# A change to a kernel

A Trainium2 kernel in raw Bass. Each change is traced through the code before it is run; then its result is given, and at the end why.

## The inputs

From the reference program:

~~~python
kernel_name = 'mk_decoder_preln_d1_seqx_r4_4030d6'
~~~

The reference program's inputs, by name, type and shape:

~~~text
x: float32 [8, 512, 256]
ctx_1024: float32 [8, 64, 256]
L0_attn_W_in: float32 [1024, 256]
L0_attn_conv_w: float32 [512, 1, 4]
L0_attn_conv_b: float32 [512]
L0_attn_W_x: float32 [96, 512]
L0_attn_W_dt: float32 [512, 64]
L0_attn_b_dt: float32 [512]
L0_attn_A_log: float32 [512, 16]
L0_attn_D_skip: float32 [512]
L0_attn_W_out: float32 [256, 512]
L0_xattn_Wq: float32 [256, 256]
L0_xattn_bq: float32 [256]
L0_xattn_Wk: float32 [256, 256]
L0_xattn_bk: float32 [256]
L0_xattn_Wv: float32 [256, 256]
L0_xattn_bv: float32 [256]
L0_xattn_Wo: float32 [256, 256]
L0_xattn_bo: float32 [256]
L0_ffn_Wfc_s: float32 [256, 1024]
L0_ffn_bfc_s: float32 [1024]
L0_ffn_Wproj_s: float32 [1024, 256]
L0_ffn_bproj_s: float32 [256]
L0_ffn_Wr: float32 [256, 8]
L0_ffn_Wfc: float32 [8, 256, 1024]
L0_ffn_bfc: float32 [8, 1024]
L0_ffn_Wproj: float32 [8, 1024, 256]
L0_ffn_bproj: float32 [8, 256]
~~~

## The kernel

This version passes the check below. Parts that the changes do not touch are left out, as marked.

~~~python
def build(nc, d):
    import concourse.bass as bass
    from concourse import mybir
    from contextlib import ExitStack
    BF16 = mybir.dt.bfloat16
    F32, F32R, I32 = mybir.dt.float32, mybir.dt.float32r, mybir.dt.int32
    ALU = mybir.AluOpType
    ACT = mybir.ActivationFunctionType
    AX = mybir.AxisListType.X
    P = 128
    B, L, D = d["x"].shape
    N = B * L
    TILES, TB = N // P, L // P
    KD = D // P
    S = d["ctxT"].shape[2] // B
    EI, NS = d["A_log"].shape
    KE = EI // P
    R = d["W_dtT"].shape[0]
    H = 16
    DK = D // H
    HH = H // KD
    NP = H // 2
    PW = 2 * DK
# ... lines 24 to 31 left out
    SCALE = DK ** -0.5
# ... lines 33 to 35 left out
    with ctx:
        class Place:
            def __init__(self, at):
                self.at = at
            def __call__(self, name, shape, dt=F32):
                held = 4
                for n in shape[1:]:
                    held *= n
                t = nc.alloc_sbuf_tensor_at(name, list(shape), dt, offset=self.at)
                self.at += -(-held // 64) * 64
                return t
        sb = Place(-(-nc.sbuf_base // 64) * 64)
        X = sb("X", [P, TILES, D])
        ident = sb("ident", [P, P])
# ... lines 50 to 63 left out
        PS = ctx.enter_context(nc.psum_tensor("PS", [P, 8, 512], F32))
        RG = nc.dram_tensor("routed_rows", [E * ROOM, ROW], F32, kind="Internal").ap()
        def phase_sems(c, names):
            return [c.enter_context(nc.semaphore(n)) for n in names.split()]
# ... lines 68 to 71 left out
        def pool_wait(pool, sem, value):
            pool.wait_ge(sem, value)
            pool.sem_inc(pool_waits, 1)
# ... lines 75 to 82 left out
        def norm_rstd(pool, done, before):
            nc.gpsimd.tensor_tensor(vare[:], mv[:, :, 1], eps4, ALU.add).then_inc(done, 1)
            pool_wait(pool, done, before + 1)
            nc.gpsimd.tensor_tensor(rstd[:], vare[:], half4, ALU.pow).then_inc(done, 1)
        def norm_apply(b, eng=nc.vector, part=range(TB)):
            for t in part:
                last = eng.tensor_scalar(hn[:, t, :], X[:, TB * b + t, :], mv[:, t, 0:1], rstd[:, t:t + 1],
                                         ALU.subtract, ALU.mult)
            return last
        def product(out, w, x, first=True, last=True):
            (wh, wl), (xh, xl) = w, x
            nc.tensor.matmul(out, wh, xh, start=first, stop=False)
            nc.tensor.matmul(out, wh, xl, start=False, stop=False)
            return nc.tensor.matmul(out, wl, xh, start=False, stop=last)
        def low(eng, out, whole, high):
            return eng.tensor_tensor(out, whole, high.bitcast(F32), ALU.subtract)
        SLOT = KE * NS // B
        PWB = 4
        prior = sb.at
# ... lines 102 to 105 left out
        sz = Place(prior)("sz", [P, B, KE * L])
        ab = Place(max(sb.at, prior + 4 * B * KE * L))
        causal = ab("causal", [P, HH * S])
        causal16 = ab("causal16", [P, HH * S], BF16)
        ident16 = ab("ident16", [P, P], BF16)
        yD = ab("yD", [P, KE * L])
        hT_at = ab.at
        hT = ab("hT", [P, 2, KD, L])
        wq, wk, wv, wo = (ab(n, [P, KD, D]) for n in ("wq", "wk", "wv", "wo"))
# ... lines 115 to 124 stand in the diff
            win = tmp("win", [P, KD, EI])
            wout_at = tmp.at
            wout = tmp("wout", [P, KE, D])
            kbd_at = tmp.at
            wx = tmp("wx", [P, KE, R + 2 * NS])
# ... lines 130 to 133 left out
            steps = tmp("steps", [P, L - 1])
            onesrow = tmp("onesrow", [P, L])
# ... lines 136 to 140 left out
            pw = tmp("pw", [P, PWB, L - 1])
            kern = tmp("kern", [P, KE, L])
            kbd = Place(kbd_at)("kbd", [P, B, KD, HG * S])
            gh = [Place(hT_at)("gh0", [P, KE * L], F32R), Place(kbd_at + 4 * B * KD * HH * S)("gh1", [P, KE * L], F32R)]
            gl = Place(prior)("gl", [P, B, KE * L], F32R)
            wouts = (Place(win_at)("wouth", [P, KE, D], F32R), Place(wout_at)("woutl", [P, KE, D], F32R))
            x_in = phase_sems(c, " ".join("x_in_%d" % b for b in range(B)))
            hn_ready = phase_sems(c, "hn_ready_by_dve hn_ready_by_pool")
            z_copied = phase_sems(c, "z_copied_by_act z_copied_by_dve")
            (consts_in, w_in, win_in, kv_in, late_in, small_mm, dve_done, act_done, pw_ready, pw_used, s_chain,
             hn_var, hn_rstd, hT_psum, hT_ready, z_psum, sz_ready, w_split, g_high, g_low, yD_ready, g_ready, o_psum,
             x1_ready, k_psum, kT_ready, v_psum, v_ready, vz, k_ready) = phase_sems(c, """consts_in w_in win_in kv_in
                late_in small_mm dve_done act_done pw_ready pw_used s_chain hn_var hn_rstd hT_psum hT_ready
                z_psum sz_ready w_split g_high g_low yD_ready g_ready o_psum x1_ready k_psum kT_ready v_psum
                v_ready vz k_ready""")
            W_IN, KV_IN, LATE_IN = 16 * 6, 16 * 8, 16 * 7
            with nc.Block() as block:
                @block.sync
                def _(sp):
# ... lines 160 to 168 left out
                    for dst, src in ((ident[:], d["ident"]), (small[:], d["small"])):
# ... lines 170 to 175 left out
                    for k in range(KD):
                        for j in range(2):
                            sp.dma_start(ctx2[:, k, :, j, :],
                                         d["ctxT"][k].rearrange("p (b s) -> p b s", s=S)).then_inc(kv_in, 16)
# ... lines 180 to 186 left out
                    for dst, src in ((tri[:], d["tri"]), (causal[:], d["causal"]), (bq[:], d["bq"]),
                                     (bo[:], d["bo"].to_broadcast([P, D]))):
# ... lines 189 to 191 left out
                def _(pe):
# ... lines 193 to 206 left out
                    def transposes(b):
# ... lines 208 to 211 left out
                        for t in range(TB):
                            for k in range(KD):
                                last = nc.tensor.transpose(PS[:, 4 + k, t * P:(t + 1) * P],
                                                           hn[:, t, k * P:(k + 1) * P], ident[:])
# ... lines 216 to 255 left out
                    def out_part(b):
                        pe.wait_ge(g_low, b + 1)
                        for t in range(TB):
                            if t % 2 == 0:
                                pe.wait_ge(x1_ready, 2 * b + t // 2 + 1)
                            for e in range(KE):
                                at = e * L + t * P
                                last = product(PS[:, 6 + t // 2, (t % 2) * D:(t % 2 + 1) * D],
                                               (gh[b % 2][:, at:at + P], gl[:, b, at:at + P]),
                                               [w[:, e, :] for w in wouts], e == 0, e == KE - 1)
                            if t % 2:
                                last.then_inc(o_psum, 1)
# ... lines 268 to 270 left out
                def _(dve):
                    n = [0]
                    def link(ins):
                        n[0] += 1
                        ins.then_inc(s_chain, 1)
                        dve.wait_ge(s_chain, n[0])
# ... lines 277 to 299 left out
                    link(nc.vector.tensor_scalar(na, t_, -1.0, None, ALU.mult))
# ... lines 301 to 307 left out
                    link(nc.vector.tensor_tensor(ln, ln, ex, ALU.mult))
                    link(nc.vector.tensor_scalar(dl[:, 7, :], u, -1.0, 1e-30, ALU.add, ALU.max))
                    link(nc.vector.reciprocal(dl[:, 7, :], dl[:, 7, :]))
                    link(nc.vector.tensor_tensor(ln, ln, dl[:, 7, :], ALU.mult))
                    link(nc.vector.tensor_scalar(na, u, 1.0, None, ALU.is_equal))
                    link(nc.vector.tensor_tensor(na, na, ex, ALU.mult))
# ... lines 314 to 316 left out
                    link(nc.vector.tensor_scalar(rate[:], rate[:], -2.0 ** -40, None, ALU.mult))
                    for k in range(KE):
                        last = nc.vector.tensor_scalar(rate[:, k, :], rate[:, k, :], dlt_[:, k:k + 1],
                                                       None, ALU.mult)
                    link(last)
                    nc.vector.tensor_scalar(rate[:], rate[:], -1e4 * 2.0 ** -40, 2.0 ** 40, ALU.max,
                                            ALU.mult).then_inc(dve_done, 1)
                    link(nc.vector.tensor_tensor(bc[:, 0:NS], bc[:, 0:NS], bc[:, NS:2 * NS], ALU.mult))
                    for k in range(KE):
                        last = nc.vector.tensor_scalar(coef[:, k, :], bc[:, 0:NS], dlt_[:, k:k + 1],
                                                       None, ALU.mult)
# ... lines 328 to 332 left out
                    for i in range(KE * NS):
# ... lines 334 to 346 left out
                        if i % SLOT == SLOT - 1:
                            dve.wait_ge(z_psum, KE * b + KE)
                            nc.vector.tensor_copy(sz[:, b, (KE - 1) * L:], PS[:, KE - 1, :]).then_inc(z_copied[1], 1)
# ... lines 350 to 352 left out
                        nc.vector.scalar_tensor_tensor(
                            kern[:, k, 1:L], pw[:, i % PWB, :], coef[:, k, m:m + 1], kern[:, k, 1:L],
                            ALU.mult, ALU.add).then_inc(pw_used, 1)
                    for k in range(KE):
                        dve.wait_ge(pw_used, KE * (NS - 1) + k + 1)
                        nc.vector.tensor_tensor_scan(yD[:, k * L:(k + 1) * L], onesrow[:], kern[:, k, :],
                                                     dsk[:, k:k + 1], ALU.mult, ALU.add).then_inc(yD_ready, 1)
                    def residual(b):
                        for i in range(2):
                            dve.wait_ge(o_psum, 2 * b + i + 1)
                            xs = X[:, TB * b + 2 * i:TB * b + 2 * i + 2, :].rearrange("p t d -> p (t d)")
                            nc.vector.tensor_tensor(xs, xs, PS[:, 6 + i, :], ALU.add).then_inc(x1_ready, 1)
                    def gate(b):
                        dve.wait_ge(sz_ready, b + 1)
                        nc.vector.tensor_tensor(sz[:, b, :], sz[:, b, :], yD[:], ALU.mult).then_inc(g_ready, 1)
                    dve.wait_ge(late_in, LATE_IN)
                    nc.vector.tensor_copy(causal16[:], causal[:])
                    nc.vector.tensor_copy(ident16[:], ident[:])
# ... lines 371 to 374 left out
                    for b in range(B):
# ... lines 376 to 379 left out
                        if b:
                            residual(b - 1)
# ... lines 382 to 387 left out
                    residual(B - 1)
                    dve.wait_ge(x1_ready, 2 * B + 2)
                @block.scalar
                def _(act):
# ... lines 392 to 397 left out
                    def evac(b):
# ... lines 399 to 401 left out
                        for k in range(KD):
                            nc.scalar.activation(hT[:, b % 2, k, :], PS[:, 4 + k, :], ACT.Copy).then_inc(hT_ready, 1)
                    COPY_AT = (3, 5, 6)
                    def z_copy(b, e):
                        act.wait_ge(z_psum, KE * b + e + 1)
                        nc.scalar.activation(sz[:, b, e * L:(e + 1) * L], PS[:, e, :],
                                             ACT.Copy).then_inc(z_copied[0], 1)
# ... lines 409 to 427 left out
                    def high(b):
                        act.wait_ge(g_ready, b + 1)
                        if b >= 2:
                            act.wait_ge(o_psum, 2 * (b - 1))
                        nc.scalar.activation(gh[b % 2][:], sz[:, b, :], ACT.Copy).then_inc(g_high, 1)
# ... lines 433 to 436 left out
                    nc.scalar.activation(wouts[0][:], wout[:], ACT.Copy).then_inc(w_split, 1)
                    high(0)
                    act.wait_ge(vz, 1)
                    for b in range(B):
                        act.wait_ge(v_psum, 2 * (b // 2) + 2)
                        for h in range(2):
                            rows = slice(h * S, (h + 1) * S)
                            dst = vbd[rows, b, :].rearrange("p (j c) -> p j c", c=PW)[:, :, h * DK:(h + 1) * DK]
                            src = PS[rows, b // 2, (b % 2) * D:(b % 2 + 1) * D].rearrange("p (j c) -> p j c", c=2 * DK)
                            nc.scalar.activation(dst, src[:, :, h * DK:(h + 1) * DK],
                                                 ACT.Copy).then_inc(v_ready, 1)
                    for b in range(1, B):
                        if b < B - 1:
                            silu(b + 1)
                        high(b)
                @block.gpsimd
                def _(pool):
# ... lines 454 to 462 stand in the diff
                        norm_rstd(pool, hn_rstd, 2 * b)
                        pool_wait(pool, hn_rstd, 2 * b + 2)
                        if b:
                            pool_wait(pool, hT_psum, b)
                        norm_apply(b, nc.gpsimd, range(TB // 2, TB)).then_inc(hn_ready[1], 1)
                    pool_wait(pool, yD_ready, KE)
                    for b in range(B):
                        for m in range(KD):
                            dst = kbd[:, b, m, :].rearrange("p (h s) -> p h s", s=S)
                            last = nc.gpsimd.tensor_tensor(
                                dst, kT[:, m, b, :].unsqueeze(1).to_broadcast([P, HG, S]),
                                groupmask.unsqueeze(2).to_broadcast([P, HG, S]), ALU.mult)
                    last.then_inc(k_ready, 1)
                    pool_wait(pool, k_ready, 1)
                    pool_wait(pool, hn_var, B + 1)
                    norm_rstd(pool, hn_rstd, 2 * B)
        with ExitStack() as c:
            tmp = Place(kbd_at + 4 * B * KD * HG * S)
            gap = Place(sb.at)
            old = Place(win_at)
            NG = P // 32
            wqp = [gap("wq" + n, [P, KD, D], F32R) for n in "hl"]
            wop = [gap("wo" + n, [P, KD, D], F32R) for n in "hl"]
            oTp = [gap("oT" + n, [P, KD, L], F32R) for n in "hl"]
            qT = old("qT", [P, 2, KD, L])
            prT = tmp("prT", [P, KD, NG, L])
            oT = tmp("oT", [P, KD, L])
            mxpad = tmp("mxpad", [P, TB, P])
            mxh = tmp("mxh", [P, L], F32R)
# ... lines 492 to 497 stand in the diff
            hTp = [hTp_at("hTb" + n, [P, KD, L], F32R) for n in "hl"]
            lowrow = small[:, 20:21]
# ... lines 500 to 510 stand in the diff
                return range(2 * i, 2 * i + 2)
            with nc.Block() as block:
                @block.sync
                def _(sp):
# ... lines 515 to 519 left out
                def _(pe):
                    def transpose_x(b, i):
                        u = 2 * b + i
                        pe.wait_ge(hn_ready, TB * b + 2 * i + 2)
                        if u:
                            pe.wait_ge(hT_ready, u)
                        for t in pair(i):
                            for k in range(KD):
# ... lines 528 to 542 stand in the diff
                        if i:
                            pe.wait_ge(n_max, i)
                        for m in range(KD):
                            for half in range(2):
                                rows = slice(half * P // 2, (half + 1) * P // 2)
                                at = PS[:, 4 + half, :].rearrange("p (i m n) -> p i m n", i=2, m=KD)[:, :, m, :]
                                last = nc.tensor.matmul(
                                    at, qT[rows, b % 2, m, t * P:(t + 1) * P],
                                    kbd[rows, b, m, :].rearrange("p (i n) -> p i n", i=2),
                                    start=m == 0, stop=t > 0 and m == KD - 1, skip_group_check=True)
                                if t and m == KD - 1:
                                    last.then_inc(n_psum, 1)
                        if t == 0:
                            for half in range(2):
                                nc.tensor.matmul(PS[:, 4 + half, :], ident16[:], causal16[:], start=False, stop=True,
                                                 skip_group_check=True).then_inc(n_psum, 1)
                    def transpose_maxima(b):
                        pe.wait_ge(mx_twice, b + 1)
                        if b > 1:
                            pe.wait_ge(x2_ready, 2 * (b - 1))
                        for t in range(TB):
                            last = nc.tensor.transpose(PS[:, MB, t * P:(t + 1) * P], mxpad[:, t, :], ident[:])
                        last.then_inc(mxT_psum, 1)
                    def key_scores(b, m):
                        pe.wait_ge(mx_ready, b + 1)
# ... lines 568 to 574 stand in the diff
                                             qT[rows, b % 2, m, :], start=True, stop=False, skip_group_check=True)
                        for j in range(NG):
                            rows = slice(32 * j, 32 * j + 32)
                            nc.tensor.matmul(PS[:, j, :], sel[rows, m, :], mxT[rows, :], start=False, stop=False,
                                             skip_group_check=True)
                        for j in range(NG):
                            nc.tensor.matmul(PS[:, j, 0:S], ident16[:], causalT16[:], start=False, stop=True,
                                             skip_group_check=True).then_inc(s_psum, 1)
                    def weigh_values(b):
# ... lines 584 to 596 stand in the diff
                        if u:
                            pe.wait_ge(x2_ready, u)
                        for t in pair(i):
                            for k in range(KD):
                                last = product(PS[:, YB, t % 2 * D:(t % 2 + 1) * D],
                                               [x[:, k, t * P:(t + 1) * P] for x in oTp],
                                               [w[:, k, :] for w in wop], k == 0, k == KD - 1)
                        last.then_inc(y_psum, 1)
# ... lines 605 to 617 stand in the diff
                        ahead, after, behind = b + 1 < B, b + 2 < B, b > 0
                        key_scores(b, 0)
                        if ahead:
                            row_scores(b + 1, 0)
                        if after:
                            transpose_x(b + 2, 0)
                        if behind:
                            project_o(b - 1, 0)
                        if ahead:
                            row_scores(b + 1, 1)
# ... lines 628 to 635 stand in the diff
                            row_scores(b + 1, 3)
# ... lines 637 to 644 stand in the diff
                def _(act):
                    def x_high(b, i):
                        act.wait_ge(hT_psum, 2 * b + i + 1)
                        nc.scalar.activation(hTp[0][:, :, 2 * i * P:2 * (i + 1) * P],
                                             PS[:, XB, :].rearrange("p (k n) -> p k n", k=KD),
                                             ACT.Copy).then_inc(hT_high, 1)
                    def evac_q(b, m):
                        act.wait_ge(q_psum, KD * b + m + 1)
                        nc.scalar.activation(qT[:, b % 2, m, :], PS[:, QB[m], :], ACT.Identity,
                                             bias=bq[:, m:m + 1]).then_inc(qT_ready, 1)
                    def exps(b, m):
                        for j in range(NG):
                            act.wait_ge(s_psum, 2 * NG * b + NG * m + j + 1)
                            nc.scalar.activation(prT[:, m, j, :], PS[:, j, :], ACT.Exp, scale=SCALE).then_inc(p_ready, 1)
# ... lines 659 to 666 stand in the diff
                        x_high(0, i)
                    nc.scalar.activation(wop[0][:], wo[:], ACT.Copy).then_inc(w_high, 1)
                    for m in range(KD):
                        evac_q(0, m)
                    for i in range(2):
# ... lines 672 to 675 left out
                    for b in range(B):
# ... lines 677 to 681 left out
                        if after:
                            x_high(b + 2, 1)
                        if b < 4:
                            if b == 0:
                                act.wait_ge(ws_in, 32)
# ... lines 687 to 697 stand in the diff
                    def rstds(i):
                        pool_wait(pool, hn_var, i + 1)
                        norm_rstd(pool, hn_rstd, 2 * i)
                    def add_bo(b):
                        pool_wait(pool, hn_ready, TB * b + TB)
# ... lines 703 to 706 left out
                    nc.gpsimd.memset(mxpad[:], 0.0).then_inc(mx_zeroed, 1)
                    rstds(1)
                    add_bo(0)
                    for b in range(1, B):
# ... lines 711 to 713 left out
                        if b in (5, 6):
                            if b == 5:
                                pool_wait(pool, ws_high, 4)
                            parts, whole = ((wfs, fcraw), (wps, prraw))[b - 5]
                            low(nc.gpsimd, parts[1][:], whole[:], parts[0][:]).then_inc(ws_low, 1)
                    rstds(B)
                @block.vector
                def _(dve):
                    n = [0]
                    def link(ins):
                        n[0] += 1
                        ins.then_inc(s_chain, 1)
                        dve.wait_ge(s_chain, n[0])
                    def stats_part(b):
                        norm_stats(link, [X[:, TB * b + t, :] for t in range(TB)]).then_inc(hn_var, 1)
                    def apply_part(b, t):
# ... lines 730 to 733 left out
                        nc.vector.tensor_scalar(hn[:, t, :], X[:, j, :], mv[:, t, 0:1], rstd[:, t:t + 1],
                                                ALU.subtract, ALU.mult).then_inc(hn_ready, 1)
                    def x_low(b, i):
                        dve.wait_ge(hT_high, 2 * b + i + 1)
                        cols = slice(2 * i * P, 2 * (i + 1) * P)
                        low(nc.vector, hTp[1][:, :, cols], PS[:, XB, :].rearrange("p (k n) -> p k n", k=KD),
                            hTp[0][:, :, cols]).then_inc(hT_ready, 1)
                    def maxima(b, t):
                        dve.wait_ge(n_psum, 2 * (TB * b + t) + 2)
                        nc.vector.tensor_reduce(mxpad[:, t, :].rearrange("p (j c) -> p j c", j=NG)[:, :, 0:4],
                                                PS[:, 4:6, :].rearrange("p a (h s) -> p (a h) s", s=S),
                                                op=ALU.max, axis=AX).then_inc(n_max, 1)
                    def maxima_twice(b):
                        dve.wait_ge(n_max, TB * b + TB)
                        pad = mxpad[:].rearrange("p t (j c) -> p (t j) c", j=NG)
                        nc.vector.tensor_copy(pad[:, :, 4:8], pad[:, :, 0:4]).then_inc(mx_twice, 1)
                    def maxima_split(b):
# ... lines 751 to 760 stand in the diff
                    def residual(b, i):
                        dve.wait_ge(bo_added, TB * b + 2 * i + 2)
                        dve.wait_ge(y_psum, 2 * b + i + 1)
                        xs = X[:, TB * b + 2 * i:TB * b + 2 * i + 2, :].rearrange("p t d -> p (t d)")
                        nc.vector.tensor_tensor(xs, xs, PS[:, YB, :], ALU.add).then_inc(x2_ready, 1)
# ... lines 766 to 768 left out
                    low(nc.vector, wqp[1][:], wq[:], wqp[0][:]).then_inc(w_split, 1)
# ... lines 770 to 777 left out
                    dve.wait_ge(mx_zeroed, 1)
# ... lines 779 to 789 left out
                    for b in range(B):
                        ahead, after, behind = b + 1 < B, b + 2 < B, b > 0
                        if behind:
# ... lines 793 to 800 left out
                        if behind:
                            residual(b - 1, 0)
                        if b + 3 < B:
                            stats_part(b + 3)
                        if ahead:
# ... lines 806 to 813 stand in the diff
                        if b + 3 < B:
                            for t in range(TB):
                                apply_part(b + 3, t)
                        if b == B - 2:
                            dve.wait_ge(hn_ready, TB * B)
                            dve.wait_ge(x2_ready, 2)
                            norm_stats(link, [X[:, u, :] for u in range(TB)]).then_inc(hn_var, 1)
                        if b == B - 1:
# ... lines 822 to 831 stand in the diff
                        residual(B - 1, i)
                    dve.wait_ge(x2_ready, 2 * B)
        with ExitStack() as c:
            tmp = Place(sb.at)
            wfc = [tmp("wfc" + n, [P, 2, KD, HID], F32R) for n in "hl"]
            wpr = [tmp("wpr" + n, [P, 2, KH, D], F32R) for n in "hl"]
            held_back_at = tmp.at - 4 * KH * D
            bfc = tmp("bfc", [P, E, KH])
            carry = tmp("carry", [P, E])
            (w_in, hn_var, hn_rstd, hn_ready, hT_psum, hT_ready, h_psum, h_ready, y_psum, x3_ready,
             l_psum, l_read, chosen, r_psum, r_read, gates_exp, slots_ready, rows_ready, hn_copied, scattered,
             bias_added, carry_ready, pads_stored, stored, s_chain, pads_zeroed, wr_split, hT_high,
             l_ready, raw_in, e_high, e_low, lT_psum, lT_ready, ends_ready, wr_in) = phase_sems(
# ... lines 845 to 856 left out
            def split_high(par):
                for k in range(KD):
                    nc.scalar.activation(wfc[0][:, par, k], fcraw[:, k], ACT.Copy).then_inc(e_high, 1)
                for k in range(KD):
                    ks = slice(k * KH // KD, (k + 1) * KH // KD)
                    nc.scalar.activation(wpr[0][:, par, ks], prraw[:, ks], ACT.Copy).then_inc(e_high, 1)
            experts_at = tmp.at
            first_rows = Place(experts_at)
            xr = first_rows("xr", [P, 2, ROW])
            x_in, = phase_sems(ctx, "d_x_in")
            rg = RG.rearrange("(n h p) c -> n p h c", h=2, p=P)
            tm = Place(experts_at)
            wr = tm("wr", [P, KD, E])
            lT = tm("lT", [E, L])
            wrp = [tm("wr" + n, [P, KD, E], F32R) for n in "hl"]
            xT_odd = Place(held_back_at)
            xTs = [[tm("xT0" + n, [P, KD, L], F32R) for n in "hl"], [xT_odd("xT1" + n, [P, KD, L], F32R) for n in "hl"]]
            bfs = tm("bfs", [P, KH])
            bps = tm("bps", [P, D])
            act32 = tm("act32", [P, 2, L])
            hid = [tm("hid" + n, [P, KH, L], F32R) for n in "hl"]
# ... lines 878 to 892 left out
            def shared_sync(sp):
                sp.dma_start(wr[:], d["Wr"].rearrange("(k p) e -> p k e", p=P)).then_inc(wr_in, 16)
                for dst, src in ((bfs[:], d["bfc_s"]), (bps[:], d["bproj_s"].to_broadcast([P, D])),
# ... lines 896 to 917 left out
            def shared_tensor(pe, routed_first):
                def transposes(b):
# ... lines 920 to 923 left out
                    for t in range(TB):
                        for k in range(KD):
                            last = nc.tensor.transpose(PS[:, 4 + k, t * P:(t + 1) * P],
                                                       hn[:, t, k * P:(k + 1) * P], ident[:])
                    last.then_inc(hT_psum, 1)
                def up(b, js):
                    for j in js:
                        pe.wait_ge(h_ready, KH * b + j + 1)
                        js = slice(j * P, (j + 1) * P)
                        for k in range(KD):
                            last = product(PS[:, j % 4, :], [w[:, k, js] for w in wfs],
                                           [x[:, k, :] for x in xTs[b % 2]], k == 0, k == KD - 1)
                        last.then_inc(h_psum, 1)
                def logits(b):
                    pe.wait_ge(hT_ready, KD * b + KD)
                    for k in range(KD):
                        last = product(PS[0:E, 4, :], [w[:, k, :] for w in wrp],
                                       [x[:, k, :] for x in xTs[b % 2]], k == 0, k == KD - 1)
                    last.then_inc(lT_psum, 1)
                def transpose_logits(b):
                    pe.wait_ge(lT_ready, b + 1)
                    pe.sem_inc(pe_waits, 1)
                    for t in range(TB):
                        last = nc.tensor.transpose(PS[:, 5, t * E:(t + 1) * E], lT[0:E, t * P:(t + 1) * P],
                                                   ident[0:E, 0:E])
                    last.then_inc(l_psum, 1)
                def ranks(b):
# ... lines 951 to 959 left out
                    last.then_inc(r_psum, 1)
                def down(b, tiles):
                    for t in tiles:
                        if t % 2 == 0:
                            pe.wait_ge(x3_ready, TB * b + t + 2)
                        for j in range(KH):
                            if t == 0:
                                pe.wait_ge(l_ready, KH * b + j + 1 + 2)
                            last = product(PS[:, 6 + t // 2, (t % 2) * D:(t % 2 + 1) * D],
                                           [h[:, j, t * P:(t + 1) * P] for h in hid],
                                           [w[:, j, :] for w in wps], j == 0, j == KH - 1)
                        if t % 2:
                            last.then_inc(y_psum, 1)
                def whole(b, first=2):
# ... lines 974 to 997 left out
                whole(0, 4)
                for b in range(1, B):
                    whole(b)
            def shared_scalar(act):
                def evac(b):
                    act.wait_ge(hT_psum, b + 1)
                    for k in range(KD):
                        nc.scalar.activation(xTs[b % 2][0][:, k, :], PS[:, 4 + k, :], ACT.Copy).then_inc(hT_high, 1)
# ... lines 1006 to 1013 left out
                def copy_rows(b):
                    if b:
                        act.wait_ge(scattered, 16 * 2 * TB * b)
                    nc.scalar.activation(rows[:, :, 0:D], hn[:], ACT.Copy).then_inc(hn_copied, 1)
# ... lines 1018 to 1020 left out
                def evac_logits(b):
                    act.wait_ge(lT_psum, b + 1)
                    nc.scalar.activation(lT[0:E, :], PS[0:E, 4, :], ACT.Copy).then_inc(lT_ready, 1)
                def whole(b, first=2):
# ... lines 1025 to 1044 left out
                whole(0, 4)
                for b in range(1, B):
                    whole(b)
            def shared_gpsimd(pool):
                def rstds(b):
                    pool_wait(pool, hn_var, b + 1)
                    norm_rstd(pool, hn_rstd, 2 * b)
                def add_bias(b):
                    pool_wait(pool, hn_ready, b + 1)
# ... lines 1054 to 1056 left out
                def send_rows(b):
                    pool_wait(pool, slots_ready, b + 1)
                    nc.gpsimd.tensor_copy(rows[:, :, D:ROW], meta[:]).then_inc(rows_ready, 1)
                    nc.gpsimd.tensor_copy(slotc[:], slot[:]).then_inc(rows_ready, 1)
                    pool_wait(pool, rows_ready, 2 * b + 4)
                    pool_wait(pool, hn_copied, b + 1)
# ... lines 1063 to 1067 left out
                pool_wait(pool, w_in, W_IN)
# ... lines 1069 to 1080 left out
                pool_wait(pool, e_low, 2)
                pool_wait(pool, x_in, 16)
                load_weights(pool, 1)
                pool_wait(pool, scattered, 16 * 2 * TB * B)
            def shared_vector(dve, routed_first):
                n = [0]
                def link(ins):
                    n[0] += 1
                    ins.then_inc(s_chain, 1)
                    dve.wait_ge(s_chain, n[0])
# ... lines 1091 to 1100 left out
                def first_of(score, top, choice):
                    link(nc.vector.tensor_reduce(top, score, op=ALU.max, axis=AX))
                    link(nc.vector.tensor_tensor(lg[:, 2, :, :], score,
                                                 top.unsqueeze(2).to_broadcast([P, TB, E]), ALU.is_equal))
                    link(nc.vector.tensor_tensor(lg[:, 2, :, :], lg[:, 2, :, :],
                                                 tiew.unsqueeze(1).to_broadcast([P, TB, E]), ALU.mult))
                    link(nc.vector.tensor_reduce(m4[:, 4, :], lg[:, 2, :, :], op=ALU.max, axis=AX))
                    link(nc.vector.tensor_tensor(choice, lg[:, 2, :, :],
                                                 m4[:, 4, :].unsqueeze(2).to_broadcast([P, TB, E]),
                                                 ALU.is_equal))
                def choose(b):
# ... lines 1112 to 1116 left out
                    link(nc.vector.scalar_tensor_tensor(lg[:, 1, :, :], oh[:, 0, :, :], -BIG, lg[:, 0, :, :],
                                                        ALU.mult, ALU.add))
# ... lines 1119 to 1132 left out
                def place_rows(b):
                    dve.wait_ge(r_psum, b + 1)
                    link(nc.vector.tensor_tensor(pos,
                                                 PS[:, 5, TB * E:2 * TB * E].rearrange("p (t e) -> p t e", e=E),
                                                 carry[:].unsqueeze(1).to_broadcast([P, TB, E]), ALU.add))
                    nc.vector.tensor_tensor(carry[:], carry[:], PS[:, 5, 2 * TB * E:(2 * TB + 1) * E],
                                            ALU.add).then_inc(r_read, 1)
                def place_slots(b, m):
                    if m == 0:
                        dve.wait_ge(rows_ready, 2 * b + 2)
                    link(nc.vector.tensor_tensor(lg[:, 4 + m, :, :], pos, oh[:, m, :, :], ALU.mult))
                    link(nc.vector.tensor_reduce(m4[:, 5 + m, :], lg[:, 4 + m, :, :], op=ALU.add, axis=AX))
                    link(nc.vector.tensor_copy(slot[:, :, m], m4[:, 5 + m, :]))
                def place_gates(b):
                    dve.wait_ge(gates_exp, b + 1)
                    for m, sign in enumerate((0.5, -0.5)):
                        link(nc.vector.tensor_scalar(m4[:, 7, :], m4[:, 3, :], sign, 0.5, ALU.mult, ALU.add))
                        link(nc.vector.tensor_tensor(lg[:, 4 + m, :, :], oh[:, m, :, :],
                                                     m4[:, 7, :].unsqueeze(2).to_broadcast([P, TB, E]),
# ... lines 1152 to 1156 left out
                def residual(b, halves):
                    dve.wait_ge(bias_added, TB * b + TB)
                    for i in halves:
                        dve.wait_ge(y_psum, 2 * b + i + 1)
                        xs = X[:, bass.ds(TB * b + 2 * i, 2), :].rearrange("p t d -> p (t d)")
                        nc.vector.tensor_tensor(xs, xs, PS[:, 6 + i, :], ALU.add).then_inc(x3_ready, 2)
# ... lines 1163 to 1183 left out
                def whole(b, first=2):
# ... lines 1185 to 1232 left out
            def routed_stage():
# ... lines 1234 to 1244 left out
                (x_psum, xT_ready, xr_free, h_psum, h_ready, y_psum, y_read, y_ready, gate_ready,
                 added, y_sent, b_in, xT_high, l_ready, be_ready) = phase_sems(c, """d_x_psum d_xT_ready d_xr_free d_h_psum
# ... lines 1247 to 1290 left out
                def routed_tensor(pe):
                    def one(g, e, par, i):
# ... lines 1293 to 1300 left out
                        for h in range(2):
# ... lines 1302 to 1307 left out
                            last.then_inc(y_psum, 1)
                    every_block(pe, one, lambda pair, e, par: pe.wait_ge(e_low, e * 2 + 2))
                def routed_scalar(act):
                    act.sem_inc(h_ready, HELD)
                    def x_high(g):
                        act.wait_ge(x_psum, g + 1)
                        nc.scalar.activation(xTp[0][:].rearrange("p k n -> p (k n)"), PS[:, 4, :],
                                             ACT.Copy).then_inc(xT_high, 1)
# ... lines 1316 to 1327 left out
                    def head(pair, e, par):
                        nc.scalar.activation(be[:, par, :], bfc[:, bass.ds(e, 1), :].rearrange("p a j -> p (a j)"),
                                             ACT.Copy).then_inc(be_ready, 1)
# ... lines 1331 to 1334 left out
                    nc.scalar.dma_start(bpr[:].rearrange("p e d -> p (e d)"),
                                        d["bproj"].to_broadcast([P, E * D])).then_inc(b_in, 16)
                    every_block(act, gelus, head)
                def routed_gpsimd(pool):
                    pool.sem_inc(y_sent, 1)
                    pool_wait(pool, stored, 16 * B + 16)
                    def send(g, e, par, i):
                        pool_wait(pool, y_ready, g * 2 + 2)
# ... lines 1343 to 1346 left out
                        pool_wait(pool, added, g * 32 + 32)
                        pool.sem_inc(y_sent, 1)
                        with pool.If(i * E + e < E - 2):
                            pool_wait(pool, e_low, e * 2 + 4)
# ... lines 1351 to 1353 left out
                def routed_vector(dve):
                    dve.sem_inc(y_read, 2)
                    def one(g, e, par, i):
# ... lines 1357 to 1371 left out
                        for h in range(2):
                            dve.wait_ge(y_psum, g * 2 + h + 1)
# ... lines 1374 to 1376 left out
                        for h in range(2):
                            dve.wait_ge(y_read, g * 2 + 3 + h)
                            nc.vector.tensor_scalar(y[:, h, :], y[:, h, :], gate[:, h:h + 1], None,
                                                    ALU.mult).then_inc(y_ready, 1)
# ... lines 1381 to 1409 left out
def kernel(x, ctx_1024, L0_attn_W_in, L0_attn_conv_w, L0_attn_conv_b, L0_attn_W_x, L0_attn_W_dt, L0_attn_b_dt,
# ... lines 1411 to 1418 left out
    P = 128
    Bb, L, D = nd(x).shape
    S = nd(ctx_1024).shape[1]
# ... lines 1422 to 1470 left out
~~~

## The check

Each version is built for the chip and then run in the instruction-level simulator with its race detector on. The run must end, and the outputs must be finite and agree with the reference within bounds. A version can fail by a data race, a semaphore race, a deadlock, NaN or inf, wrong values, a read of memory that it has not written, or a refusal by the build. The simulator fills memory that was never written with NaN and refuses most reads of bytes that still belong to an earlier tile. The race detector takes semaphore waits and drains, with what follows from them, as order. Queue order serves between TensorE's matmuls and transposes, except in the row-tile case below; on another engine it does not order a compute instruction's write after an earlier compute instruction's read, whatever the distance. It also counts as data races, when nothing orders them, two engines on one PSUM bank and 32-partition quadrant, reads included; two matmuls from different row tiles of one tiling mode into one bank and quadrant; and two Pool instructions in which different Q7 cores both read or both write the same 16 partitions, the cores being counted from each operand's start partition. A wait on an engine's compute instruction covers its earlier compute instructions. Most reads of SBUF or PSUM bytes last written under another tensor's name are refused, padding included.

## Change 1, to the kernel above

~~~diff
--- before.py
+++ after.py
@@ -115,10 +115,11 @@
         bq, bk = ab("bq", [P, KD]), ab("bk", [P, KD])
         bv = ab("bv", [1, D])
         bo = ab("bo", [P, D])
+        ctx2_at = ab.at
         ctx2 = ab("ctx2", [P, KD, B, 2, S])
         kT = ab("kT", [P, KD, B, S])
         vbd = ab("vbd", [P, B, NP * PW])
-        onesbd = ab("onesbd", [P, PW])
+        onesbd = ab("onesbd", [P, KD, PW])
         with ExitStack() as c:
             tmp = Place(ab.at)
             win_at = tmp.at
@@ -454,9 +455,10 @@
                     nc.gpsimd.memset(vbd[:], 0.0).then_inc(vz, 1)
                     nc.gpsimd.memset(onesbd[:], 0.0).then_inc(vz, 1)
                     pool_wait(pool, vz, 2)
-                    for h in range(2):
-                        nc.gpsimd.memset(onesbd[h * S:(h + 1) * S, h * DK:(h + 1) * DK], 1.0).then_inc(vz, 1)
-                        pool_wait(pool, vz, 3 + h)
+                    for m in range(KD):
+                        for h in range(2):
+                            nc.gpsimd.memset(onesbd[h * S:(h + 1) * S, m, 2 * m + h:2 * m + h + 1], 1.0).then_inc(vz, 1)
+                            pool_wait(pool, vz, 3 + 2 * m + h)
                     pool_wait(pool, consts_in, 32)
                     for b in range(B):
                         pool_wait(pool, hn_var, b + 1)
@@ -492,6 +494,10 @@
             mxT = tmp("mxT", [P, L], F32R)
             selraw = tmp("selraw", [P, KD, P])
             sel = tmp("sel", [P, KD, P], F32R)
+            used = Place(ctx2_at)
+            denT = used("denT", [P, L])
+            rec = used("rec", [P, TB, NG, 4])
+            recs = used("recs", [P, KD, TB, P])
             causalT = tmp("causalT", [P, S])
             causalT16 = tmp("causalT16", [P, S], BF16)
             hTp_at = Place(hT_at)
@@ -500,11 +506,12 @@
             (hn_var, hn_rstd, hn_ready, hT_psum, hT_ready, q_psum, qT_ready, bo_added, n_psum, n_max, mx_twice,
              mxT_psum, mx_high, mx_ready, s_psum, p_ready, o_psum, o_divided, oT_high, oT_ready, y_psum, x2_ready,
              s_chain, ws_in, ws_high, ws_low, hT_high, w_high, w_split, t_in, consts_ready,
-             mx_zeroed) = phase_sems(
+             mx_zeroed, den_psum, den_ready, dT_psum, rec_ready, r_psum, o_copied, recs_ready) = phase_sems(
                 c, """b_hn_var b_hn_rstd b_hn_ready b_hT_psum b_hT_ready b_q_psum b_qT_ready b_bo_added b_n_psum
                 b_n_max b_mx_twice b_mxT_psum b_mx_high b_mx_ready b_s_psum b_p_ready b_o_psum b_o_divided
                 b_oT_high b_oT_ready b_y_psum b_x2_ready b_chain b_ws_in b_ws_high b_ws_low b_hT_high b_w_high
-                b_w_split b_t_in b_consts_ready b_mx_zeroed""")
+                b_w_split b_t_in b_consts_ready b_mx_zeroed b_den_psum
+                b_den_ready b_dT_psum b_rec_ready b_r_psum b_o_copied b_recs_ready""")
             XB, YB, MB = 6, 7, 7
             QB = (6, 4)
             def pair(i):
@@ -528,15 +535,14 @@
                                 last = nc.tensor.transpose(PS[:, XB, (k * 2 + t % 2) * P:(k * 2 + t % 2 + 1) * P],
                                                            hn[:, t, k * P:(k + 1) * P], ident[:])
                         last.then_inc(hT_psum, 1)
-                    def project_q(b):
+                    def project_q(b, m):
                         pe.wait_ge(hT_ready, 2 * b + 2)
                         if b:
                             pe.wait_ge(n_max, TB * b)
-                        for m in range(KD):
-                            for k in range(KD):
-                                last = product(PS[:, QB[m], :], [w[:, k, m * P:(m + 1) * P] for w in wqp],
-                                               [x[:, k, :] for x in hTp], k == 0, k == KD - 1)
-                            last.then_inc(q_psum, 1)
+                        for k in range(KD):
+                            last = product(PS[:, QB[m], :], [w[:, k, m * P:(m + 1) * P] for w in wqp],
+                                           [x[:, k, :] for x in hTp], k == 0, k == KD - 1)
+                        last.then_inc(q_psum, 1)
                     def row_scores(b, t):
                         i = TB * b + t
                         pe.wait_ge(qT_ready, KD * b + KD)
@@ -568,7 +574,7 @@
                         if m:
                             pe.wait_ge(p_ready, 2 * NG * b + NG)
                         elif b:
-                            pe.wait_ge(o_divided, KD * b)
+                            pe.wait_ge(o_divided, b)
                         for j in range(NG):
                             rows = slice(32 * j, 32 * j + 32)
                             nc.tensor.matmul(PS[:, j, :], kbd[rows, b, m, j % 2 * P:(j % 2 + 1) * P],
@@ -584,13 +590,26 @@
                         pe.wait_ge(p_ready, 2 * NG * b + 2 * NG)
                         for m in range(KD):
                             for j in range(NG):
+                                last = nc.tensor.matmul(PS[32 * j:32 * j + 32, 2, :], onesbd[:, m, :], prT[:, m, j, :],
+                                                        start=m == 0, stop=m == KD - 1, skip_group_check=True)
+                        last.then_inc(den_psum, 1)
+                        for m in range(KD):
+                            for j in range(NG):
                                 at = (m * NG + j) * PW
-                                nc.tensor.matmul(PS[32 * j:32 * j + 32, m, :], vbd[:, b, at:at + PW],
-                                                 prT[:, m, j, :], start=True, stop=True, skip_group_check=True)
-                            for j in range(NG):
-                                last = nc.tensor.matmul(PS[32 * j:32 * j + 32, 2 + m, :], onesbd[:],
+                                last = nc.tensor.matmul(PS[32 * j:32 * j + 32, m, :], vbd[:, b, at:at + PW],
                                                         prT[:, m, j, :], start=True, stop=True, skip_group_check=True)
-                            last.then_inc(o_psum, 1)
+                        last.then_inc(o_psum, 1)
+                    def transpose_sums(b):
+                        pe.wait_ge(den_ready, b + 1)
+                        for t in range(TB):
+                            last = nc.tensor.transpose(PS[:, 3, t * P:(t + 1) * P], denT[:, t * P:(t + 1) * P], ident[:])
+                        last.then_inc(dT_psum, 1)
+                    def spread_inverse(b):
+                        for m in range(KD):
+                            pe.wait_ge(recs_ready, KD * b + m + 1)
+                            for t in range(TB):
+                                last = nc.tensor.transpose(PS[:, 2 + m, t * P:(t + 1) * P], recs[:, m, t, :], ident[:])
+                        last.then_inc(r_psum, 1)
                     def project_o(b, i):
                         u = 2 * b + i
                         pe.wait_ge(oT_ready, KD * b + KD)
@@ -605,13 +624,15 @@
                     for i in range(2):
                         transpose_x(0, i)
                     pe.wait_ge(w_split, 1)
-                    project_q(0)
+                    for m in range(KD):
+                        project_q(0, m)
                     for t in range(TB):
                         row_scores(0, t)
                         if t % 2:
                             transpose_x(1, t // 2)
                     transpose_maxima(0)
-                    project_q(1)
+                    for m in range(KD):
+                        project_q(1, m)
                     pe.wait_ge(w_split, 2)
                     pe.wait_ge(consts_ready, 1)
                     for b in range(B):
@@ -628,8 +649,6 @@
                         key_scores(b, 1)
                         if ahead:
                             row_scores(b + 1, 2)
-                        if behind:
-                            project_o(b - 1, 1)
                         if after:
                             transpose_x(b + 2, 1)
                         if ahead:
@@ -637,8 +656,13 @@
                         weigh_values(b)
                         if ahead:
                             transpose_maxima(b + 1)
+                        transpose_sums(b)
                         if after:
-                            project_q(b + 2)
+                            for m in range(KD):
+                                project_q(b + 2, m)
+                        spread_inverse(b)
+                        if behind:
+                            project_o(b - 1, 1)
                     for i in range(2):
                         project_o(B - 1, i)
                 @block.scalar
@@ -659,8 +683,24 @@
                     def maxima_high(b):
                         act.wait_ge(mxT_psum, b + 1)
                         nc.scalar.activation(mxh[:], PS[:, MB, :], ACT.Copy).then_inc(mx_high, 1)
+                    def evac_sums(b):
+                        act.wait_ge(den_psum, b + 1)
+                        nc.scalar.activation(denT[:], PS[:, 2, :], ACT.Copy).then_inc(den_ready, 1)
+                    def evac_o(b):
+                        act.wait_ge(o_psum, b + 1)
+                        if b:
+                            act.wait_ge(oT_ready, KD * b)
+                        nc.scalar.activation(oT[:].rearrange("p m n -> p (m n)"),
+                                             PS[:, 0:2, :].rearrange("p a n -> p (a n)"), ACT.Copy).then_inc(o_copied, 1)
+                    def spread(b, m):
+                        act.wait_ge(rec_ready, b + 1)
+                        nc.scalar.activation(recs[:, m].rearrange("p t (j c d) -> p (t j) c d", j=NG, c=2),
+                                             rec[:].rearrange("p t j c -> p (t j) c")[:, :, 2 * m:2 * m + 2].unsqueeze(3)
+                                             .to_broadcast([P, TB * NG, 2, DK]), ACT.Copy).then_inc(recs_ready, 1)
                     def o_high(b, m):
-                        act.wait_ge(o_divided, KD * b + m + 1)
+                        act.wait_ge(o_divided, b + 1)
+                        if b:
+                            act.wait_ge(y_psum, 2 * b)
                         nc.scalar.activation(oTp[0][:, m, :], oT[:, m, :], ACT.Copy).then_inc(oT_high, 1)
                     nc.scalar.activation(wqp[0][:], wq[:], ACT.Copy).then_inc(w_high, 1)
                     for i in range(2):
@@ -687,11 +727,15 @@
                             to, whole = ((wfs, fcraw), (wps, prraw))[b // 2]
                             part = slice(b % 2 * (whole.shape[1] // 2), (b % 2 + 1) * (whole.shape[1] // 2))
                             nc.scalar.activation(to[0][:, part], whole[:, part], ACT.Copy).then_inc(ws_high, 1)
+                        evac_sums(b)
                         if ahead:
                             maxima_high(b + 1)
+                        evac_o(b)
                         for m in range(KD):
+                            spread(b, m)
                             if after:
                                 evac_q(b + 2, m)
+                        for m in range(KD):
                             o_high(b, m)
                 @block.gpsimd
                 def _(pool):
@@ -751,10 +795,16 @@
                         dve.wait_ge(mx_high, b + 1)
                         nc.vector.scalar_tensor_tensor(mxT[:], mxh[:].bitcast(F32), lowrow, PS[:, MB, :],
                                                        ALU.mult, ALU.add).then_inc(mx_ready, 1)
-                    def divide(b, m):
-                        dve.wait_ge(o_psum, KD * b + m + 1)
-                        link(nc.vector.reciprocal(oT[:, m, :], PS[:, 2 + m, :]))
-                        nc.vector.tensor_tensor(oT[:, m, :], PS[:, m, :], oT[:, m, :], ALU.mult).then_inc(o_divided, 1)
+                    def invert_sums(b):
+                        dve.wait_ge(dT_psum, b + 1)
+                        nc.vector.reciprocal(rec[:].rearrange("p t j c -> p (t j) c"),
+                                             PS[:, 3, :].rearrange("p (j c) -> p j c", c=32)[:, :, 0:4]).then_inc(rec_ready, 1)
+                    def divide(b):
+                        dve.wait_ge(o_copied, b + 1)
+                        dve.wait_ge(r_psum, b + 1)
+                        whole = oT[:].rearrange("p m n -> p (m n)")
+                        nc.vector.tensor_tensor(whole, whole, PS[:, 2:4, :].rearrange("p a n -> p (a n)"),
+                                                ALU.mult).then_inc(o_divided, 1)
                     def o_low(b, m):
                         dve.wait_ge(oT_high, KD * b + m + 1)
                         low(nc.vector, oTp[1][:, m, :], oT[:, m, :], oTp[0][:, m, :]).then_inc(oT_ready, 1)
@@ -806,8 +856,6 @@
                             maxima(b + 1, 2)
                         if after:
                             x_low(b + 2, 1)
-                        if behind:
-                            residual(b - 1, 1)
                         if ahead:
                             maxima(b + 1, 3)
                             maxima_twice(b + 1)
@@ -822,10 +870,12 @@
                             dve.wait_ge(hn_rstd, 2 * B + 2)
                             dve.wait_ge(hT_psum, 2 * B)
                             norm_apply(0)
-                        divide(b, 0)
                         if ahead:
                             maxima_split(b + 1)
-                        divide(b, 1)
+                        invert_sums(b)
+                        divide(b)
+                        if behind:
+                            residual(b - 1, 1)
                     for m in range(KD):
                         o_low(B - 1, m)
                     for i in range(2):
~~~

### Trace

1. Hunks in order.
- 115: `ctx2_at` recorded; `onesbd` becomes `[P, KD, PW]`.
- 454: four memsets of ones instead of two, on `vz`.
- 492: `denT`, `rec`, `recs` placed over `ctx2`.
- 500: seven new semaphores.
- 528: `project_q` takes m.
- 568: `key_scores` waits `o_divided` at b instead of KD*b.
- 584: `weigh_values` puts sums in bank 2 and values in banks 0 and 1; `transpose_sums` (bank 3) and `spread_inverse` (banks 2, 3) are new.
- 605, 628, 637: PE order; `project_o(b - 1, 1)` moves to the end of the iteration.
- 659, 687: ACT gains `evac_sums`, `evac_o`, `spread`.
- 751: DVE gains `invert_sums` and a whole `divide`.
- 806, 822: `residual(b - 1, 1)` moves behind `divide(b)`.

2. Sizes. `PS[:, XB, (k * 2 + t % 2) * P ...]` filling 512 columns gives KD=2, D=256; H=16 gives DK=16, PW=32. `onesbd[h * S:(h + 1) * S]` over 128 rows gives S=64, and NG=4, TB=4, L=512. B is at least 7 because of `if b in (5, 6)`.

3. `onesbd` memsets: is the count on `vz` right? Two increments come from the zeroing. Then (m,h) = (0,0), (0,1), (1,0), (1,1) wait 3, 4, 5, 6 by `3 + 2 * m + h`. Each wait equals the increments issued so far. ACT's `act.wait_ge(vz, 1)` still means the zeroing of `vbd`. Columns 0 to 3 get ones, the rest stay zero. The tensor grows by 128 bytes per partition.

4. Overlay on `ctx2`. `denT` takes 2048 bytes, `rec` 4\*4\*4\*4 = 256, `recs` 2\*4\*128\*4 = 4096, in all 6400. `ctx2` has 2\*B\*2\*64\*4 = 1024B bytes, at least 7168 for B=7, so `kT` is not reached. Are old bytes read under a new name? `evac_sums` writes all of `denT`, the reciprocal writes 16 groups of 4, which is all of `rec`, and each `spread` writes 16\*2\*16 = 512 elements, all of `recs[:, m]`. Each is written before its reader's wait.

5. Arithmetic of the sums. Row 32j+2m+h of bank 2 gets the sum over head half h of `prT[:, m, j]`; start at m=0 clears bank 2 in quadrant j, and m=1 adds. After the transpose, token rows hold column 32j+c, and `[:, :, 0:4]` takes c=2m+h. `spread` copies `rec[.., 2m+c]` to 32j+16c+d, and the second transpose returns that to partition 32j+16h+d, the row order of the value product. The values agree with what `divide` needs, and all its reciprocals are of softmax sums, not of the zero columns.

6. Bank and buffer reuse. Bank 2 is rewritten by `spread_inverse` after PE waited `den_ready`, so ACT's read is over. Bank 3 is rewritten after `recs_ready`, which follows `rec_ready`, hence the DVE read. `key_scores(b, 0)` waits `o_divided` b; `divide(b-1)` waited `o_copied` and `r_psum`, so banks 0 to 3 are free. `evac_o(b)` waits `oT_ready` KD*b, after the readers of `oT`. `o_high(b)` waits `y_psum` 2b, so `oTp[0]` is no longer being read. These orders hold.

7. Operand rules. `divide` has one PSUM input, banks 2 and 3, and one SBUF input, which the PSUM page of the Trainium skill allows a VectorE instruction. `spread` has partition plus three free dims on both sides. The new sum matmuls have K=128 and output partitions 32j, matching the column-tile rule. Nothing refused here.

8. Now the moved `project_o(b - 1, 1)` and `residual(b - 1, 1)`: does anything between the old and the new place wait for them? Waits on `x2_ready` in PE are in `project_o` (`if u: pe.wait_ge(x2_ready, u)`) and in `transpose_maxima`: `if b > 1: pe.wait_ge(x2_ready, 2 * (b - 1))`. The latter protects bank 7, since `XB, YB, MB = 6, 7, 7` makes the projection and maxima share it. The diff leaves that wait alone.

9. First trip, b=0. PE calls `transpose_maxima(1)`; 1 > 1 is false, so no wait. It waits `mx_twice` 2, given by DVE's `maxima_twice(1)` earlier in its own trip. `transpose_sums(0)` waits `den_ready` 1, from ACT's `evac_sums(0)` ahead of `maxima_high(1)`. DVE does `maxima_split(1)`, `invert_sums(0)`; ACT spreads; `spread_inverse(0)` and `divide(0)` finish. `behind` is false. This trip can complete.

10. Second trip, b=1. PE: `project_o(0, 0)` raises `y_psum` to 1; DVE's `residual(0, 0)` raises `x2_ready` to 1. After `weigh_values(1)`, PE calls `transpose_maxima(2)`: 2 > 1, so it waits `x2_ready` at 2*(2-1) = 2. The second increment can only be `residual(0, 1)`, which waits `y_psum` at 2*0+1+1 = 2. That comes from `project_o(0, 1)`, which PE now issues after `spread_inverse(1)`, behind the same wait. PE is blocked on itself.

11. Can something else raise `x2_ready`? Its only printed increment is in `residual`. A starting offset would contradict `project_o`, where unit u waits for u earlier residuals, and the closing `dve.wait_ge(x2_ready, 2 * B)`. DVE adds a second obstacle: `residual(0, 1)` now stands behind `maxima_split(2)`, which waits `mx_high` 3, from ACT's `maxima_high(2)`, which waits `mxT_psum` 3, from the blocked transpose. So the cycle closes through DVE and ACT as well.

12. Could the old order have met it? There `project_o(b - 1, 1)` stood before `weigh_values(b)` and `residual(b - 1, 1)` before `maxima(b + 1, 3)`, so the count 2b was reachable. The move removed this and left the threshold at 2b, while only 2b-1 can be reached at that point. Every schedule meets it at b=1, since the queues take waits in program order.

13. Weighing. The new data path, overlay and bank handover hold as far as the printed lines show. The certain fault is the wait in `transpose_maxima(2)` for a residual whose projection is queued behind it. The forecast is a deadlock in the attention phase, in the second trip of the batch loop, with PE stopped at `x2_ready` 1 of 2.

Verdict before the run: it deadlocks (chance of passing: 3 in 100).

### Result

The version deadlocked.

~~~text
DeadlockException: Deadlock detected!
simulate(): machine quiescent with 24 timeline(s) still parked — deadlock:
  core 0 I-2062: parked on SemWait { wait: SyncWait { sync_type: semaphore, id: 167, ant_name: Some("b_x2_ready"), wait_mode: sem_ge_imm, wait_value: Some(2), wait_reg: None }, receive_overhead_ns: 29 }
  core 0 I-3025: parked on SemWait { wait: SyncWait { sync_type: semaphore, id: 157, ant_name: Some("b_mxT_psum"), wait_mode: sem_ge_imm, wait_value: Some(3), wait_reg: None }, receive_overhead_ns: 8 }
  core 0 I-3326: parked on SemWait { wait: SyncWait { sync_type: semaphore, id: 146, ant_name: Some("b_hn_var"), wait_mode: sem_ge_imm, wait_value: Some(6), wait_reg: None }, receive_overhead_ns: 8 }
[cut]
~~~

## Trying a fix

Step 10 found it: I-2062, parked on `b_x2_ready` at 2, is `transpose_maxima(2)` waiting for `residual(0, 1)`; `b_mxT_psum` 3 is its follower. The message is cut. Bank 7 then holds only unit 2b-4, so the repair must wait for 2b-3 residuals, keeping the moves.

~~~diff
--- before.py
+++ after.py
@@ -566,5 +566,5 @@
                         pe.wait_ge(mx_twice, b + 1)
                         if b > 1:
-                            pe.wait_ge(x2_ready, 2 * (b - 1))
+                            pe.wait_ge(x2_ready, 2 * b - 3)
                         for t in range(TB):
                             last = nc.tensor.transpose(PS[:, MB, t * P:(t + 1) * P], mxpad[:, t, :], ident[:])
~~~

For maxima 2 the wait is 1, reached by `residual(0, 0)`. The new risk is `project_o(b - 1, 1)` overwriting unread maxima in bank 7. Its preceding `recs_ready` wait follows `rec_ready`, and `invert_sums(b)` stands behind `maxima_split(b + 1)`, which waited for `mx_high`, so both readers are covered. A wait in left-out lines, or a data fault that the deadlock hid, remains possible. Chance of passing: 86 in 100.

The patched version passed the check.

The run confirms that the count of 2b-3 in `transpose_maxima(b)` cures the deadlock with the moved projection and residual kept, and no second fault showed in the simulator; the patched version was not run on a chip. The patch adds no order and gives up no part of the change. The order on bank 7 stays implied, through `recs_ready`, `rec_ready` and the place of `maxima_split(b + 1)` before `invert_sums(b)`.

## Why change 1 failed

The rule comes from the code: a wait cannot be met by an increment that depends on a later instruction of the same queue. The earlier passing kernel has this threshold, but there `project_o(b - 1, 1)` and its residual came before it. A chip would likely hang too (not run): the Trainium skill's page on debugging hangs lists unsatisfiable semaphore waits as a cause.

The trace in hindsight. The forecast was right. Step 10 decided it, and step 11's chain through ACT shows in the second parked line. Step 2's B of at least 7 is an inference from `if b in (5, 6)`, and step 6 takes the calls of `o_low` inside the loop from left-out lines. The result settles step 11's doubt about another increment of `x2_ready`. It does not settle steps 4 to 7 by itself; the patched version, which keeps that overlay and those banks, passed the simulator.

To carry over. When a change moves a producer and its evacuation later in their queues, recompute every wait threshold on that evacuation's semaphore that now stands ahead of the producer or the evacuation, in its own queue or in one that it waits for, and recheck any PSUM bank that the moved instructions share with others.
